# A change to a kernel

A Trainium2 kernel in raw Bass. Each change is traced through the code before it is run; then its result is given, and at the end why.

## The inputs

The reference program's inputs, by name, type and shape:

~~~text
x: float32 [16, 112, 256]
ctx_1024: float32 [16, 375, 256]
L0_attn_wq: float32 [256, 64]
L0_attn_bq: float32 [64]
L0_attn_wk: float32 [256, 64]
L0_attn_bk: float32 [64]
L0_attn_wv: float32 [256, 64]
L0_attn_bv: float32 [64]
L0_attn_wo: float32 [64, 256]
L0_attn_bo: float32 [256]
L0_xattn_Wqkv: float32 [256, 768]
L0_xattn_bqkv: float32 [768]
L0_xattn_Wqkv_aux: float32 [256, 768]
L0_xattn_bqkv_aux: float32 [768]
L0_xattn_Wo: float32 [256, 256]
L0_xattn_bo: float32 [256]
L0_xattn_g: float32 [16]
L0_ffn_W_exp: float32 [256, 1024]
L0_ffn_b_exp: float32 [1024]
L0_ffn_up_weights: float32 [10, 512, 2, 2]
L0_ffn_up_bias: float32 [1024]
L0_ffn_down_weights: float32 [10, 512, 2, 2]
L0_ffn_W_con: float32 [1024, 256]
L0_ffn_b_con: float32 [256]
L0_ffn_down_bias: float32 [256]
L1_attn_qkv_w: float32 [768, 256]
L1_attn_out_w: float32 [256, 256]
L1_xattn_W_q: float32 [256, 256]
L1_xattn_W_kv: float32 [256, 512]
L1_ffn_w_gate: float32 [704, 256]
L1_ffn_w_up: float32 [704, 256]
L1_ffn_w_down: float32 [256, 704]
~~~

## The kernel

This version passes the check below. Parts that the changes do not touch are left out, as marked.

~~~python
from contextlib import ExitStack
import concourse.bass as bass
from concourse import mybir
F32 = mybir.dt.float32
BF16 = mybir.dt.bfloat16
I32 = mybir.dt.int32
ACT = mybir.ActivationFunctionType
ALU = mybir.AluOpType
AX = mybir.AxisListType
B, T, D = 16, 112, 256
TC, KT = 375, 125
NK = TC // KT
KD = D // 128
G = 4
NG = B // G
H, HD = 16, 16
HS = 64
HID = 1024
NHT = HID // 128
# ... lines 20 to 30 left out
NORMS = {"a": 0, "x": NG, "f": 2 * NG, "r": 2 * NG + B, "c": 3 * NG + B, "m": 3 * NG + 2 * B}
# ... lines 32 to 38 left out
def bcast(ap, dim, n):
    shape = list(ap.shape)
    shape.insert(dim, n)
    return ap.unsqueeze(dim).broadcast_to(shape)
def build(nc, a, c, out):
    with ExitStack() as ctx:
        def sb(name, shape, dt=F32):
            return ctx.enter_context(nc.sbuf_tensor(name, shape, dt))
# ... lines 47 to 49 left out
        PS = ps("PS", [128, 4, 512])
        PT = ps("PT", [128, 2, 512])
        PO = ps("PO", [128, 2, 512])
        X = sb("X", [T, B, D])
# ... lines 54 to 64 stand in the diff
        a_bqk = sb("a_bqk", [HS, 2])
        a_bv = sb("a_bv", [T, HS])
        a_bo = sb("a_bo", [T, D])
        x_w = sb("x_w", [128, KD, 3 * D])
# ... lines 69 to 75 left out
        x_g = sb("x_g", [T, H])
        x_gate = sb("x_gate", [T, 2, H])
        x_gates = sb("x_gates", [T, KD, 2, 2, 4])
        pmask = sb("pmask", [128, 8])
        x_kb = sb("x_kb", [128, 2, KD, 2])
        x_qb = sb("x_qb", [128, KD, 2])
        f_up = sb("f_up", [128, KD, HID])
        f_down = sb("f_down", [128, NHT, D])
        f_hb = sb("f_hb", [128, NHT])
# ... lines 85 to 91 stand in the diff
        c_wv = sb("c_wv", [128, KD, D])
        m_raw = sb("m_raw", [128, NCH, CHB * BLK])
        m_wgu = (f_up[:, :, 0:FF], f_down[:].rearrange("p t d -> p (t d)")[:, 0:KD * FF].rearrange("p (k n) -> p k n", k=KD))
        m_wd = x_w[:].rearrange("p k n -> p (k n)").rearrange("p (t d) -> p t d", d=D)
# ... lines 96 to 101 left out
        xn = sb("xn", [T, G, D])
        xnT = sb("xnT", [128, KD, G * T])
        tick_v = sb("tick_v", [1, 3])
# ... lines 105 to 107 left out
        qT = sb("qT", [128, KD, 4 * T])
        kT = sb("kT", [128, KD, T + TC])
        vv = sb("vv", [KT, NK + 1, H, HD + 1])
        qm = sb("qm", [128, H, T])
        ctxn = sb("ctxn", [KT, NK, D])
        ctxT = sb("ctxT", [128, KD, TC])
        prob = sb("prob", [T, 2, 2, T + TC])
        probT = sb("probT", [KT, 2, NK + 1, T])
        negmax = sb("negmax", [T, H, 2])
        sums = sb("sums", [T, 2, 2, H])
        rden = sb("rden", [T, 2, H])
        o_main = sb("o_main", [T, H, HD])
        o_aux = sb("o_aux", [T, H, HD])
        oT = sb("oT", [128, KD, T])
# ... lines 122 to 128 stand in the diff
        vv_b = big[0:KT, o:o + (NK + 1) * H * (HD + 1)].rearrange("p (t h e) -> p t h e", t=NK + 1, h=H)
        o += (NK + 1) * H * (HD + 1)
        rms = big[:, 2 * NK * 8 * T:2 * NK * 8 * T + KD * (T + TC)].rearrange("p (k t) -> p k t", k=KD)
        def ln_vector(v, n, src, w, nb, dst=None):
            ln_measure(v, n, src, w, nb)
            ln_apply(v, n, src, w, nb, dst)
        def ln_measure(v, n, src, w, nb=1):
            for j in range(nb):
                last = v.bn_stats(stats[:, j, :], src(j))
            last.then_inc(s("ln_stats"), 1)
            v.wait_ge(s("ln_stats"), w + NORMS[n])
            v.memset(tick_v[:, 0:1], 0.0)
            for j in range(nb):
                last = v.bn_aggr(meanvar[:, j, :], stats[:, j, :])
            last.then_inc(s("ln_meanvar"), 1)
        def ln_apply(v, n, src, w, nb=1, dst=None):
            v.wait_ge(s("ln_rstd"), w + NORMS[n])
            for j in range(nb):
                last = v.tensor_scalar(dst(j) if dst else xn[:, j, :], src(j), meanvar[:, j, 0:1], rstd[:, j:j + 1],
                                       ALU.subtract, ALU.mult)
            last.then_inc(s("ln_xn"), 1)
        def ln_scalar(act, n, w, nb):
            act.wait_ge(s("ln_meanvar"), w + NORMS[n])
            act.activation(logvar[:, 0:nb], meanvar[:, 0:nb, 1], ACT.Ln,
                           bias=eps_ln[0:T, :]).then_inc(s("ln_logvar"), 1)
            act.wait_ge(s("ln_logvar"), w + NORMS[n])
            act.activation(rstd[:, 0:nb], logvar[:, 0:nb], ACT.Exp,
                           scale=-0.5).then_inc(s("ln_rstd"), 1)
        def ln_tensor(pe, count, nb, src=xn):
            pe.wait_ge(s("ln_xn"), count)
# ... lines 159 to 163 left out
        def ln_copy(act, n, w, nb):
            act.wait_ge(s("ln_tr"), w)
            act.activation(xnT[:, :, 0:nb * T], PS[:, 0:KD, 0:nb * T], ACT.Copy).then_inc(s("ln_xnT"), 1)
        def take_wait(gp, at=0):
            gp.tensor_tensor(tick_g[:, at:at + 1], tick_g[:, 3:4], tick_g[:, 4:5], ALU.add)
# ... lines 169 to 218 left out
        def p1_scalar(act):
            def body(g, w_next, w_last):
# ... lines 221 to 223 left out
                act.activation(qT[0:HS, 0, 0:G * T], PS[0:HS, 2, 0:G * T], ACT.Identity,
                               bias=a_bqk[:, 0:1]).then_inc(s("a_q"), 1)
                act.wait_ge(s("a_max"), w)
                for j in range(G):
                    last = act.activation(p1p[:, j, :], p1s[:, j, :], ACT.Exp, bias=negmax[:, j, 0:1],
                                          accum_out=sums[:, 0, 0, j:j + 1])
# ... lines 230 to 287 left out
        def rounds(engine, body):
            body(0, 1, True, False, False)
            body(1, 0, True, True, False)
            with engine.Fori(0, (B - 2) // 2, 1) as c:
                body(c * 2 + 2, 1, True, True, True)
                body(c * 2 + 3, 0, True, True, True)
            body(B, 1, False, True, True)
            body(B + 1, 0, False, False, True)
# ... lines 296 to 302 left out
        qm_flat = qm[:].rearrange("p h t -> p (h t)")
        qe = [qm_flat[:, i * KD * 2 * T:(i + 1) * KD * 2 * T].rearrange("p (m e t) -> p m e t", m=KD, e=2) for i in range(2)]
        oT2 = qm_flat[:, 8 * T:16 * T].rearrange("p (m j t) -> p m j t", m=KD, j=4)
        nm2 = prob[:].rearrange("p a b c -> p (a b c)")[:, 0:KD * 2 * 128].rearrange("p (m e r x) -> p m e r x", m=KD, e=2, r=4)
        rd2 = sums[:].rearrange("p a b h -> p (a b h)")[:, 0:16].rearrange("p (e w r) -> p e w r", e=2, w=2)
        F0, F1 = PT[:, 0, :], PT[:, 1, :]
        def has(b):
            return not isinstance(b, int) or 0 <= b < B
        def at_least(engine, name, n):
            if not isinstance(n, int) or n > 0:
                engine.wait_ge(s(name), n)
# ... lines 314 to 379 left out
            def maxima(b, m):
                for e in range(2):
                    last = pe.transpose(F1[:, e * T:(e + 1) * T], nm2[:, m, e, :, :].rearrange("p r x -> p (r x)"), ident[0:T, 0:T])
                last.then_inc(s("x_nt"), 1)
            def turned(b, m):
                at_least(pe, "x_oev", b * 2 + (m + 1))
                for j in range(4):
                    last = pe.transpose((F0, F1)[m][0:T, j * 128:(j + 1) * 128], oT2[:, m, j, :], ident[:])
                last.then_inc(s("x_tr"), 1)
# ... lines 389 to 542 left out
        def p2_vector(v):
            def maxima(r, i):
                m, e = i // 4, i // 2 % 2
                g = halves(i)[1][0]
                if not has(r):
                    return
                v.wait_ge(s("x_unit"), r * NU + (i + 1))
                for part, (lo, hi) in enumerate(((0, T), (T, T + TC))):
                    last = v.tensor_reduce(nm2[:, m, e, g:g + 2, 16 * (1 - e) + part], PS[0:T, g:g + 2, lo:hi], AX.X,
                                           ALU.max, negate=True)
                last.then_inc(s("x_max"), 1)
# ... lines 554 to 572 left out
            def body(r, par):
                vals = vals2[par]
# ... lines 575 to 669 left out
        def p3_scalar(act):
# ... lines 671 to 673 left out
            def hidden(g):
                act.preload_act_table(ACT.Gelu)
                for t in range(NHT):
                    act.wait_ge(s("f_hp"), g * NHT + (t + 1))
                    act.activation(hT[:, t, :], PS[:, t % 4, 0:G * T], ACT.Gelu,
                                   bias=f_hb[:, t:t + 1]).then_inc(s("f_h"), 1)
# ... lines 680 to 684 left out
        def p3_vector(v):
# ... lines 686 to 696 left out
            def body(g, norm_last):
                w = g + 1
                v.wait_ge(s("f_tr"), w + 1)
                v.tensor_copy(xnT[:], PT[:, :, 0:G * T]).then_inc(s("f_xnT"), 1)
                if norm_last:
                    norm(g - 1)
                    quantize_weights(g * 2 - 1)
                quantize_weights(g * 2)
                v.wait_ge(s("f_xb"), w)
                for j in range(G):
                    v.wait_ge(s("f_y"), g * G + (j + 1))
                    v.tensor_tensor(Xg[:, g, j, :], PO[0:T, j % 2, 0:D], Xg[:, g, j, :], ALU.add).then_inc(s("f_x"), 1)
            body(0, False)
            with v.Fori(1, NG, 1) as g:
                body(g, True)
            norm(NG - 1)
        def p3_gpsimd(gp):
            gp.wait_ge(s("x_xtr"), B)
            gp.sem_inc(s("f_tr"), 1)
            with gp.Fori(0, NG, 1) as g:
                w = g + 1
                gp.wait_ge(s("ln_xn"), g * G + (G + NORMS["f"]))
                gp.wait_ge(s("f_tr"), w)
# ... lines 720 to 893 stand in the diff
        oT5 = qm_flat[:, 8 * T:12 * T]
        prob5 = big[0:KT, 0:KD * NK * 8 * T].rearrange("p (n r q) -> p n r q", n=KD * NK, r=4)
        BANK_A, BANK_B = PT[:, 0, :], PT[:, 1, :]
        STEPS5 = ((0, 1), (2, 3), (4, 5))
        def p5_tensor(pe):
            def scores(q, k, j):
                for at, n in enumerate(STEPS5[j]):
                    m, t = n // NK, n % NK
                    for r in range(4):
                        rows = slice(32 * r, 32 * r + 32)
                        last = pe.matmul(PS[0:KT, r, at * 2 * T:(at + 1) * 2 * T], k[rows, m, T + t * KT:T + (t + 1) * KT],
                                         q[rows, m, :, :].rearrange("p e t -> p (e t)"), start=True, stop=True)
                last.then_inc(s("c_scores"), 1)
            def weighted(v, j):
                for n in STEPS5[j]:
                    m, t = n // NK, n % NK
                    for g in range(2):
                        for c in range(4):
                            at = (2 * m + g) * T
                            h = 4 * g + c
                            last = pe.matmul(PO[32 * c:32 * c + HD + 1, 0, at:at + T], v[:, t, 8 * m + h, :],
                                             prob5[:, n, h // 2, h % 2 * T:(h % 2 + 1) * T],
                                             start=n == 0 and g == 0, stop=t == NK - 1, skip_group_check=True)
                last.then_inc(s("c_pv"), 1)
# ... lines 918 to 931 left out
            def turned(r):
                pe.wait_ge(s("c_oT"), r - 1)
                for g in range(4):
                    last = pe.transpose(PO[0:T, 0, g * 128:(g + 1) * 128], oT5[:, g * T:(g + 1) * T], ident[:])
                last.then_inc(s("c_back"), 1)
# ... lines 937 to 962 left out
            def body(r, own, ins, heads, outs):
                q, k, v = in5[own]
                q2, k2, _ = in5[1 - own]
# ... lines 966 to 1004 left out
        def p5_scalar(act):
            def exponentials(r, j):
                act.wait_ge(s("c_scores"), (r - 1) * 3 + (j + 1))
                n = STEPS5[j][0]
                act.activation(prob5[:, n:n + 2, :, :], PS[0:KT, :, 0:4 * T].rearrange("p r (n q) -> p n r q", n=2),
                               ACT.Exp).then_inc(s("c_probs"), 1)
# ... lines 1011 to 1013 left out
            def norms(r, m):
                act.wait_ge(s("c_hs"), r * 2 + (m + 1))
                act.activation(rms[:, m, :], PH[:, 0:T + TC], ACT.Ln, scale=1.0 / HD, bias=eps_rms[:]).then_inc(s("c_ln"), 1)
                act.wait_ge(s("c_ln"), r * 2 + (m + 1))
                act.activation(rms[:, m, :], rms[:, m, :], ACT.Exp, scale=-0.5).then_inc(s("c_rs"), 1)
            def body(r, own, ins, heads, outs):
                if heads:
                    exponentials(r, 0)
                    exponentials(r, 1)
                if ins:
                    squares(r, 0)
                if outs:
                    ln_scalar(act, "m", r - 1, 1)
                if ins:
                    squares(r, 1)
                    norms(r, 0)
                    norms(r, 1)
                if heads:
                    exponentials(r, 2)
                    act.wait_ge(s("c_pv"), (r - 1) * 3 + 3)
# ... lines 1034 to 1041 stand in the diff
                o5 = PO[0:T, 0, :].rearrange("p (h e) -> p h e", h=H)
                v.reciprocal(rden[:, 0, :], o5[:, :, HD]).then_inc(s("c_o"), 1)
                v.wait_ge(s("c_o"), (r - 2) * 2 + 1)
                v.tensor_tensor(o_main[:], o5[:, :, 0:HD], bcast(rden[:, 0, :], 2, HD), ALU.mult).then_inc(s("c_o"), 1)
                v.wait_ge(s("c_o"), (r - 2) * 2 + 2)
                v.tensor_tensor(X[:, r - 2, :], o_main[:].rearrange("p h e -> p (h e)"), X[:, r - 2, :],
                                ALU.add).then_inc(s("c_x"), 1)
            def quantize_tokens(b):
                src = xnall[0:T, b, :].rearrange("p (n e) -> p n e", e=BLK)
                for k in range(NQX):
                    if k == 0:
                        v.wait_ge(s("ln_xn"), b + (1 + NORMS["m"]))
                        v.memset(tick_v[:, 2:3], 0.0)
# ... lines 1055 to 1058 left out
            def body(r, own, ins, heads, outs):
                _, k2, vals = in5[1 - own]
                if ins:
# ... lines 1062 to 1065 left out
                    v.tensor_copy(xnT[:, :, 0:T], PH[:, 0:KD * T].rearrange("p (k t) -> p k t", k=KD)).then_inc(s("c_xnT"), 1)
# ... lines 1067 to 1073 left out
                if ins:
                    for m in range(KD):
# ... lines 1076 to 1078 left out
                        bank = (BANK_A, BANK_B)[m]
                        v.tensor_tensor(qT[:, m, 0:T], bank[:, 0:T], rms[:, m, 0:T], ALU.mult).then_inc(s("c_q"), 1)
                        v.tensor_tensor(k2[:, m, T:T + TC], bank[:, T:T + TC], rms[:, m, T:T + TC], ALU.mult).then_inc(s("c_k"), 1)
                    v.wait_ge(s("c_vp"), r * 2 + 1)
                    v.tensor_copy(vals[:, 0:2, :, 0:HD], PH[0:KT, :].rearrange("p (t h e) -> p t h e", t=2, h=H)).then_inc(s("c_vals"), 1)
                    v.wait_ge(s("c_vp"), r * 2 + 2)
                    v.tensor_copy(vals[:, 2, :, 0:HD], BANK_A[0:KT, 0:D].rearrange("p (h e) -> p h e", h=H)).then_inc(s("c_vals"), 1)
            rounds(v, body)
        def p5_gpsimd(gp):
            def body(b, q, first=False):
                if not first:
                    gp.wait_ge(s("c_xtr"), b)
                    take_wait(gp)
                gp.tensor_copy(xn[:, 0, :], xnall[0:T, b, :]).then_inc(s("c_xs"), 1)
                for m in range(KD):
                    gp.wait_ge(s("c_q"), b * 2 + (m + 1))
                    gp.tensor_tensor(q[:, m, :, :], bcast(qT[:, m, 0:T], 1, 2), bcast(pmask[:, 2:4], 2, T),
                                     ALU.mult).then_inc(s("c_qm"), 1)
# ... lines 1097 to 1133 left out
        def p6_tensor(pe):
# ... lines 1135 to 1151 left out
            def turn(b):
# ... lines 1153 to 1167 left out
            def body(b, ahead=True):
                gate(b + 1)
                up(b + 1, 0)
                turn(b)
                up(b + 1, 1)
                if ahead:
                    tokens(b + 2)
                down(b)
# ... lines 1176 to 1185 left out
        def p6_scalar(act):
# ... lines 1187 to 1193 left out
            def turn(b):
# ... lines 1195 to 1199 left out
            def body(b, ahead=True):
                gate(b + 1)
                turn(b)
                if ahead:
                    act.wait_ge(s("m_u"), b * 2 + 4)
                    tokens(b + 2)
# ... lines 1206 to 1310 left out
        def fold_tensor(pe):
# ... lines 1312 to 1317 left out
            for n, k in enumerate(reversed(range(NS))):
# ... lines 1319 to 1321 left out
                for u in range(W2):
                    before = ident[:] if n == 0 else chain[:, u, :]
                    left, right = stages[n % 2][:, u, :], before
                    if k == 0 and u >= NHT:
                        left, right = right, left
# ... lines 1327 to 1355 left out
        def fold_vector(v):
            done = [0]
            def half(dst, src, i, k, width, which):
                pairs = [(lo, lo | 1 << k) for lo in range(NHT) if not lo >> k & 1]
                def coef(q, r, col):
                    at = 2 * r + col if i == 0 else 2 * col + r
# ... lines 1362 to 1396 left out
        def setup_loads_2(sp):
# ... lines 1398 to 1406 left out
            for dst, src in ((gu[:, 0:n // 128, :], gate[0:n].rearrange("(t p) d -> p t d", p=128)),
# ... lines 1408 to 1411 left out
                sp.dma_start(dst, src).then_inc(s("ld_d"), 16)
# ... lines 1413 to 1420 left out
        def p6_weights_tensor(pe):
            pe.wait_ge(s("m_wq"), NCH * NQX)
            pe.wait_ge(s("c_x"), B)
            for k in range(KD):
# ... lines 1425 to 1430 left out
                if k == 0:
                    for t in range(NTD):
                        n = min(128, FF - t * 128)
                        for m in range(2):
                            dst = (PT[0:n, t // 2, :] if t < 4 else PO[0:n, 0, :])[:, (t % 2) * D + m * 128:(t % 2) * D + (m + 1) * 128]
# ... lines 1436 to 1439 left out
        def p6_weights_scalar(act):
            for k in range(KD):
                act.wait_ge(s("m_wtr"), 2 * k + 1)
                for i in range(2):
                    last = act.activation(m_wgu[i][:, k, :], PS[:].rearrange("p b n -> p (b n)")[:, i * FF:(i + 1) * FF], ACT.Copy)
                last.then_inc(s("m_wcopy"), 1)
        def p6_weights_vector(v):
            v.wait_ge(s("m_wtr"), 2)
            v.tensor_copy(m_wd[:, 0:4, :], PT[:].rearrange("p b (t n) -> p (b t) n", n=D))
            v.tensor_copy(m_wd[:, 4, :], PO[:, 0, 0:D])
            v.tensor_copy(m_wd[0:64, 5, :], PO[0:64, 0, D:2 * D]).then_inc(s("m_wdcopy"), 1)
        def weights_vector(v):
            v.memset(vv[:, :, :, HD:HD + 1], 1.0).then_inc(s("consts2"), 1)
            v.wait_ge(s("consts2"), 1)
            v.wait_ge(s("r_wtr"), 1)
            for k in range(KD):
                v.tensor_copy(r_w[:, k, 0:512], PS[:, 2 * k, :])
                v.tensor_copy(r_w[:, k, 512:768], PS[:, 2 * k + 1, 0:256])
# ... lines 1458 to 1486 stand in the diff
            with nc.allow_non_contiguous_dma(reason="small biases, feature on partition"):
                sp.dma_start(X[:, 0:G, :], a["x"][0:G].rearrange("b t d -> t b d")).then_inc(s("ld_x0"), 16)
                for i, n in enumerate(("wq", "wk")):
                    sp.dma_start(a_wqk[:, :, i, :], a["L0_attn_" + n].rearrange("(k p) h -> p k h", p=128)).then_inc(s("ld_a"), 16)
# ... lines 1491 to 1496 left out
                sp.dma_start(X[:, G:B, :], a["x"][G:B].rearrange("b t d -> t b d")).then_inc(s("ld_x"), 16)
# ... lines 1498 to 1513 left out
            for lo, hi in OUT:
                sp.wait_ge(s("m_x"), hi + 1)
                sp.dma_start(out[lo:hi].rearrange("b t d -> t b d"), X[:, lo:hi, :]).then_inc(s("stored"), 16)
            sp.wait_ge(s("stored"), 16 * len(OUT))
        @block.gpsimd
# ... lines 1519 to 1528 stand in the diff
            gp.wait_ge(s("ld_w"), 16 * NW)
            gp.wait_ge(s("ld_f"), 16 * NF)
            gp.tensor_tensor(f_bo[:], f_bo[:], f_bd[:], ALU.add).then_inc(s("f_bias"), 1)
            p2_gpsimd(gp)
# ... lines 1533 to 1538 left out
        def _(act):
            act.wait_ge(s("ld_a"), 16 * 8)
            act.wait_ge(s("consts"), 3)
            act.preload_act_table_set("natural_log_exp_and_others")
            p1_scalar(act)
            act.wait_ge(s("ld_w"), 16 * NW)
            act.activation(x_gate[:, 1, :], x_g[:], ACT.Exp, scale=-1.0).then_inc(s("gate_exp"), 1)
# ... lines 1546 to 1554 left out
        def _(v):
            v.memset(eps_ln[:], LN_EPS).then_inc(s("consts"), 1)
            v.memset(eps_rms[:], RMS_EPS).then_inc(s("consts"), 1)
            v.memset(PT[:], 0.0).then_inc(s("consts"), 1)
            v.wait_ge(s("ld_x0"), 16)
# ... lines 1560 to 1566 stand in the diff
            weights_vector(v)
            v.wait_ge(s("gate_exp"), 1)
            v.tensor_scalar(x_gate[:, 1, :], x_gate[:, 1, :], 1.0, None, ALU.add).then_inc(s("gate"), 1)
            v.wait_ge(s("gate"), 1)
            v.reciprocal(x_gate[:, 1, :], x_gate[:, 1, :]).then_inc(s("gate"), 1)
            v.wait_ge(s("gate"), 2)
            v.tensor_scalar(x_gate[:, 0, :], x_gate[:, 1, :], -1.0, 1.0, ALU.mult, ALU.add).then_inc(s("gate"), 1)
# ... lines 1574 to 1580 left out
            v.wait_ge(s("r_x"), B)
# ... lines 1582 to 1586 left out
        def _(pe):
            pe.wait_ge(s("ld_a"), 16 * 8)
            pe.wait_ge(s("ld_c"), 16 * NCONST)
            pe.wait_ge(s("consts"), 5)
# ... lines 1591 to 1593 left out
            pe.wait_ge(s("ld_w"), 16 * NW)
# ... lines 1595 to 1600 left out
def constants():
    import numpy as np
    c = {}
    c["ident"] = np.eye(128, dtype=np.float32)
# ... lines 1605 to 1619 stand in the diff
        perm[p, k, 0, p & ~(1 << k)] = 1
        perm[p, k, 1, p | (1 << k)] = 1
        sel[((p >> (k + 1)) << k) + (p & ((1 << k) - 1)), k, (p >> k) & 1, p] = 1
    c["perm"], c["pair_sel"] = perm, sel
    return c
def kernel(**inputs):
# ... lines 1626 to 1630 left out
    arrays, args, consts = {}, {}, {}
    for name, value in inputs.items():
        v = _np.ascontiguousarray(value)
        arrays[f"in_{name}"] = v
        args[name] = nc.dram_tensor(f"in_{name}", v.shape, _mybir.dt.from_np(v.dtype), kind="ExternalInput").ap()
    for name, v in constants().items():
        arrays[f"const_{name}"] = v
        consts[name] = nc.dram_tensor(f"const_{name}", v.shape, _mybir.dt.from_np(v.dtype), kind="ExternalInput").ap()
# ... lines 1639 to 1642 left out
~~~

## The check

Each version is built for the chip and then run in the instruction-level simulator with its race detector on. The run must end, and the outputs must be finite and agree with the reference within bounds. A version can fail by a data race, a semaphore race, a deadlock, NaN or inf, wrong values, a read of memory that it has not written, or a refusal by the build. The simulator fills memory that was never written with NaN and refuses most reads of bytes that still belong to an earlier tile. The race detector takes semaphore waits and drains, with what follows from them, as order. Queue order serves between TensorE's matmuls and transposes, except in the row-tile case below; on another engine it does not order a compute instruction's write after an earlier compute instruction's read, whatever the distance. It also counts as data races, when nothing orders them, two engines on one PSUM bank and 32-partition quadrant, reads included; two matmuls from different row tiles of one tiling mode into one bank and quadrant; and two Pool instructions in which different Q7 cores both read or both write the same 16 partitions, the cores being counted from each operand's start partition. A wait on an engine's compute instruction covers its earlier compute instructions. Most reads of SBUF or PSUM bytes last written under another tensor's name are refused, padding included.

## Change 1, to the kernel above

~~~diff
--- before.py
+++ after.py
@@ -54,11 +54,9 @@
         ident = sb("ident", [128, 128])
         identb = sb("identb", [T, T], BF16)
         causal = sb("causal", [T, T])
-        causal4 = sb("causal4", [T, 4, T], BF16)
-        headmask = sb("headmask", [128, 8])
+        causalb = sb("causalb", [T, T], BF16)
         headsum = sb("headsum", [128, 128])
-        cosq = sb("cosq", [128, T])
-        sinq = sb("sinq", [128, T])
+        rope = sb("rope", [T, 2, HD])
         a_wqk = sb("a_wqk", [128, KD, 2, HS])
         a_wv = sb("a_wv", [128, KD, HS])
         a_wo = sb("a_wo", [HS, D])
@@ -85,7 +83,6 @@
         f_bo = sb("f_bo", [T, D])
         f_bd = sb("f_bd", [T, D])
         r_w = sb("r_w", [128, KD, 3 * D])
-        r_wr = sb("r_wr", [128, KD, 2 * D])
         r_wo = sb("r_wo", [128, KD, D])
         c_wq = sb("c_wq", [128, KD, D])
         c_wk = sb("c_wk", [128, KD, D])
@@ -122,7 +119,6 @@
         xnall = sb("xnall", [128, B, D])
         big = sb("big", [128, 9232])
         o = 2 * NK * 8 * T
-        qm_b = big[:, o:o + H * T].rearrange("p (h t) -> p h t", h=H)
         o += H * T
         kT_b = big[:, o:o + KD * (T + TC)].rearrange("p (k t) -> p k t", k=KD)
         o += KD * (T + TC)
@@ -720,174 +716,202 @@
                 take_wait(gp)
                 gp.tensor_copy(xn[:], xnallg[:, g, :, :]).then_inc(s("f_xs"), 1)
                 gp.tensor_tensor(Xg[:, g, :, :], Xg[:, g, :, :], bcast(f_bo[:], 1, G), ALU.add).then_inc(s("f_xb"), 1)
-        NQ = H // 4
-        prob4 = prob[:].rearrange("p s e c -> p s (e c)")[:, :, 0:4 * T]
-        probT4 = probT[:].rearrange("p s t q -> p s (t q)")
-        def fills4(r, f):
-            if isinstance(r, int) and r >= B:
-                return B * 4 + 2 * (r - B) + (1 if f == 0 else 2)
-            return r * 4 + (f + 1)
-        def by_half(gp, n, b, q):
-            for m in range(KD):
-                gp.wait_ge(s(n + "_q"), b * 2 + (m + 1))
-                gp.tensor_tensor(q[:, m * 8:(m + 1) * 8, :], bcast(qT[:, m, 0:T], 1, 8),
-                                 bcast(headmask[:], 2, T), ALU.mult).then_inc(s(n + "_qm"), 1)
+        at = 0
+        prob4 = big[0:T, at:at + H * T].rearrange("p (g j q) -> p g j q", g=4, j=4)
+        at += H * T
+        turned4 = big[0:T, at:at + 2 * D]
+        at += 2 * D
+        rot = big[0:T, at:at + 4 * D].rearrange("p (w n) -> p w n", w=2)
+        at += 4 * D
+        oT4 = big[:, at:at + 4 * T]
+        q4, k4 = [[qm_flat[:, (2 * i + w) * 4 * T:(2 * i + w + 1) * 4 * T].rearrange("p (m e t) -> p m e t", m=KD, e=2)
+                   for i in range(2)] for w in range(2)]
+        vals4 = (vv, vv_b)
+        IN4, TURN4, SUM4, MIX4 = PT[:, 0, :], PT[:, 1, :], PO[:, 0, :], PO[:, 1, :]
+        def rounds4(engine, body):
+            for r in range(-2, 4):
+                body(r, r % 2)
+            with engine.Fori(0, (B - 6) // 2, 1) as c:
+                body(c * 2 + 4, 0)
+                body(c * 2 + 5, 1)
+            for r in range(B - 2, B + 2):
+                body(r, r % 2)
         def p4_tensor(pe):
-            def scores(q, k, i):
-                pe.matmul(PS[0:T, i % 2, 0:4 * T], identb[:], causal4[:].rearrange("p h k -> p (h k)"),
-                          start=True, stop=False, skip_group_check=True)
-                for e in range(4):
-                    h = 4 * i + e
-                    last = pe.matmul(PS[0:T, i % 2, e * T:(e + 1) * T], q[:, h, :], k[:, h // 8, 0:T],
-                                     start=False, stop=e == 3, skip_group_check=True)
-                last.then_inc(s("r_scores"), 1)
-            def fill(r, f, ins, outs):
-                if not ins and (not outs or f not in (0, 3)):
-                    return
-                if not (isinstance(r, int) and r == 0 and f == 0) and (f < 2 or not ins):
-                    pe.wait_ge(s("r_empty"), fills4(r, f) - 1)
-                if f == 0 and ins:
-                    pe.wait_ge(s("r_xs"), r + 1)
+            def masked(left, right, turn):
+                for g in range(4):
+                    mask, eye = bcast(causalb[:], 1, 4), bcast(identb[:], 1, 4)
+                    pe.matmul(PS[0:T, g, 0:4 * T].rearrange("p (j n) -> p j n", j=4), causalb[:] if turn else identb[:],
+                              eye if turn else mask, start=True, stop=False, skip_group_check=True)
+                for m in range(KD):
+                    for e in range(2):
+                        j = 2 * m + e
+                        for g in range(4):
+                            rows = slice(32 * g, 32 * g + 32)
+                            last = pe.matmul(PS[0:T, g, j * T:(j + 1) * T], left[rows, m, e, :], right[rows, m, e, :],
+                                             start=False, stop=j == 3, skip_group_check=True)
+                return last
+            def weighted(vals):
+                for m in range(KD):
+                    for e in range(2):
+                        j = 2 * m + e
+                        for g in range(4):
+                            last = pe.matmul(SUM4[32 * g:32 * g + HD + 1, j * T:(j + 1) * T], vals[0:T, NK, 8 * m + 2 * g + e, :],
+                                             prob4[:, g, j, :], start=True, stop=True)
+                last.then_inc(s("r_pv"), 1)
+            def turned():
+                for j in range(4):
+                    last = pe.transpose(TURN4[0:T, j * 128:(j + 1) * 128], oT4[:, j * T:(j + 1) * T], ident[:])
+                last.then_inc(s("r_tr"), 1)
+            def body(r, par):
+                if has(r - 1):
+                    at_least(pe, "r_shift", r)
+                    masked(k4[1 - par], q4[1 - par], True).then_inc(s("r_st"), 1)
+                if has(r):
+                    at_least(pe, "r_kt_out", r + 1)
+                if has(r - 2):
+                    at_least(pe, "r_oev", r - 1)
+                    if not has(r):
+                        pe.wait_ge(s("r_kt_out"), B)
+                    turned()
+                if has(r + 1):
+                    at_least(pe, "r_xnT", r + 2)
                     for k in range(KD):
-                        last = pe.transpose(PS[:, 2, k * T:(k + 1) * T], xn[:, 0, k * 128:(k + 1) * 128], ident[0:T, 0:T])
-                if f == 0 and outs:
-                    pe.wait_ge(s("r_o"), (r - 2) * 2 + 2)
+                        last = pe.matmul(IN4[0:T, 0:2 * D], xnT[:, k, 0:T], r_w[:, k, 0:2 * D], start=k == 0, stop=k == KD - 1)
+                    last.then_inc(s("r_qk"), 1)
+                if has(r - 1):
+                    at_least(pe, "r_probs", r)
+                if has(r):
+                    masked(q4[par], k4[par], False).then_inc(s("r_s"), 1)
+                if has(r - 1):
+                    at_least(pe, "r_x", r - 2)
+                    at_least(pe, "r_vals", r)
+                    weighted(vals4[1 - par])
+                if has(r + 1):
+                    at_least(pe, "r_oTc", r - 2)
                     for k in range(KD):
-                        last = pe.transpose(PS[:, 2, (KD + k) * T:(KD + k + 1) * T],
-                                            o_main[:].rearrange("p h e -> p (h e)")[:, k * 128:(k + 1) * 128],
+                        last = pe.matmul(MIX4[0:T, 0:D], xnT[:, k, 0:T], r_w[:, k, 2 * D:3 * D], start=k == 0, stop=k == KD - 1)
+                    last.then_inc(s("r_vp"), 1)
+                if has(r):
+                    at_least(pe, "r_max", r + 1)
+                    for j in range(4):
+                        last = pe.transpose(IN4[:, j * T:(j + 1) * T], nm2[:, j // 2, j % 2, :, :].rearrange("p r x -> p (r x)"),
                                             ident[0:T, 0:T])
-                if f in (1, 2):
-                    for j, wt in enumerate((r_w, r_wr)):
-                        for m in range(KD):
-                            c0 = (f - 1) * D + m * 128
-                            for k in range(KD):
-                                last = pe.matmul(PS[:, 1 + f, (KD * j + m) * T:(KD * j + m + 1) * T],
-                                                 wt[:, k, c0:c0 + 128], xnT[:, k, 0:T], start=k == 0, stop=k == KD - 1)
-                if f == 3 and ins:
+                    last.then_inc(s("r_nt"), 1)
+                if has(r - 2):
+                    at_least(pe, "r_o", (r - 2) * 2 + 2)
+                    at_least(pe, "r_vals", r + 2 if has(r + 1) else B)
                     for k in range(KD):
-                        last = pe.matmul(PH[0:T, 0:D], xnT[:, k, 0:T], r_w[:, k, 2 * D:3 * D],
-                                         start=k == 0, stop=k == KD - 1)
-                if f == 3 and outs:
+                        last = pe.transpose(MIX4[:, k * T:(k + 1) * T], o_main[:].rearrange("p h e -> p (h e)")[:, k * 128:(k + 1) * 128],
+                                            ident[0:T, 0:T])
+                    last.then_inc(s("r_otr"), 1)
+                if has(r + 2):
+                    at_least(pe, "r_xs", r + 3)
+                    if has(r + 1):
+                        at_least(pe, "r_vals", r + 2)
                     for k in range(KD):
-                        last = pe.matmul(PH[0:T, D:2 * D], oT[:, k, :], r_wo[:, k, :], start=k == 0, stop=k == KD - 1)
-                last.then_inc(s("r_fill"), 1)
-            def body(r, own, ins, heads, outs):
-                q, k, v = heads_in[own]
-                q2, k2, _ = heads_in[1 - own]
-                for i in range(NQ):
-                    if heads:
-                        pe.wait_ge(s("r_probs"), (r - 1) * NQ + (i + 1))
-                        for e in range(4):
-                            last = pe.transpose(PT[0:T, i % 2, e * T:(e + 1) * T], prob4[:, i % 2, e * T:(e + 1) * T],
-                                                ident[0:T, 0:T])
-                        last.then_inc(s("r_ptr"), 1)
-                        if i + 2 < NQ:
-                            if i == 0:
-                                pe.wait_ge(s("r_qm"), (r - 1) * 2 + 2)
-                            scores(q, k, i + 2)
-                        if i == 0 and outs:
-                            pe.wait_ge(s("r_o"), (r - 2) * 2 + 2)
-                        pe.wait_ge(s("r_pT"), (r - 1) * NQ + (i + 1))
-                        for e in range(4):
-                            h = 4 * i + e
-                            last = pe.matmul(PO[0:T, 0, h * HD:(h + 1) * HD], probT4[0:T, i % 2, e * T:(e + 1) * T],
-                                             v[0:T, NK, h, 0:HD], start=True, stop=True)
-                        last.then_inc(s("r_pv"), 1)
-                    for f in ((0,), (1, 2), (3,), ())[i]:
-                        fill(r, f, ins, outs)
-                if ins:
-                    pe.wait_ge(s("r_qm"), r * 2 + 1)
-                    pe.wait_ge(s("r_empty"), r * 4 + 4)
-                    scores(q2, k2, 0)
-                    scores(q2, k2, 1)
-            rounds(pe, body)
+                        last = pe.transpose(MIX4[:, (KD + k) * T:(KD + k + 1) * T], xn[:, 0, k * 128:(k + 1) * 128], ident[0:T, 0:T])
+                    last.then_inc(s("r_xtr"), 1)
+                if has(r + 1):
+                    at_least(pe, "r_rope", (r + 1) * 2 + 2)
+                    at_least(pe, "r_o", (r - 2) * 2 + 2)
+                    for j in range(4):
+                        last = pe.transpose(TURN4[:, j * T:(j + 1) * T], turned4[:, j * 128:(j + 1) * 128], ident[0:T, 0:T])
+                    last.then_inc(s("r_kt"), 1)
+                if has(r - 2):
+                    at_least(pe, "r_oTc", r - 1)
+                    at_least(pe, "r_oev", r if has(r - 1) else B)
+                    for k in range(KD):
+                        last = pe.matmul(SUM4[0:T, 0:D], oT[:, k, :], r_wo[:, k, :], start=k == 0, stop=k == KD - 1)
+                    last.then_inc(s("r_op"), 1)
+            pe.wait_ge(s("r_ones"), 1)
+            rounds4(pe, body)
         def p4_scalar(act):
-            def body(r, own, ins, heads, outs):
-                for i in range(NQ if heads else 0):
-                    at = (r - 1) * NQ + (i + 1)
-                    act.wait_ge(s("r_max"), at)
-                    for e in range(4):
-                        h = 4 * i + e
-                        last = act.activation(prob4[:, i % 2, e * T:(e + 1) * T], PS[0:T, i % 2, e * T:(e + 1) * T],
-                                              ACT.Exp, bias=negmax[:, h, 0:1], accum_out=sums[:, own, 0, h:h + 1])
-                    last.then_inc(s("r_probs"), 1)
-                    act.wait_ge(s("r_ptr"), at)
-                    act.activation(probT4[0:T, i % 2, :], PT[0:T, i % 2, 0:4 * T], ACT.Copy).then_inc(s("r_pT"), 1)
-                if outs:
-                    ln_scalar(act, "c", r - 1, 1)
-            rounds(act, body)
+            def body(r, par):
+                if has(r - 1):
+                    act.wait_ge(s("r_st"), r)
+                    act.activation(prob4.rearrange("p g j q -> p g (j q)"), PS[0:T, :, 0:4 * T], ACT.Exp).then_inc(s("r_probs"), 1)
+                if has(r - 3):
+                    ln_scalar(act, "c", r - 2, 1)
+                if has(r - 1):
+                    act.wait_ge(s("r_pv"), r)
+                    act.activation(oT4, SUM4[:, 0:4 * T], ACT.Copy).then_inc(s("r_oev"), 1)
+                if has(r + 1):
+                    act.wait_ge(s("r_vp"), r + 2)
+                    act.activation(vals4[1 - par][0:T, NK, :, 0:HD], MIX4[0:T, 0:D].rearrange("p (h e) -> p h e", h=H),
+                                   ACT.Copy).then_inc(s("r_vals"), 1)
+                if has(r + 2):
+                    act.wait_ge(s("r_xtr"), r + 3)
+                if has(r - 2):
+                    act.wait_ge(s("r_otr"), r - 1)
+                    act.activation(oT[:].rearrange("p k t -> p (k t)"), MIX4[:, 0:KD * T], ACT.Copy).then_inc(s("r_oTc"), 1)
+                if has(r + 2):
+                    act.activation(xnT[:, :, 0:T], MIX4[:, KD * T:2 * KD * T].rearrange("p (k t) -> p k t", k=KD),
+                                   ACT.Copy).then_inc(s("r_xnT"), 1)
+                if has(r + 1):
+                    act.wait_ge(s("r_kt"), r + 2)
+                    for e in range(2):
+                        act.activation(q4[1 - par][:, :, e, :], TURN4[:, 0:2 * T].rearrange("p (m t) -> p m t", m=KD), ACT.Copy,
+                                       scale=pmask[:, 2 + e:3 + e])
+                        last = act.activation(k4[1 - par][:, :, e, :], TURN4[:, 2 * T:4 * T].rearrange("p (m t) -> p m t", m=KD),
+                                              ACT.Identity, scale=pmask[:, e:e + 1], bias=pmask[:, 4 + e:5 + e])
+                    last.then_inc(s("r_kt_out"), 1)
+            rounds4(act, body)
+            ln_scalar(act, "c", B, 1)
         def p4_vector(v):
-            def maxima(r, i):
-                v.wait_ge(s("r_scores"), (r - 1) * NQ + (i + 1))
-                v.tensor_reduce(negmax[:, 4 * i:4 * i + 4, 0], PS[0:T, i % 2, 0:4 * T].rearrange("p (h k) -> p h k", h=4),
-                                AX.X, ALU.max, negate=True).then_inc(s("r_max"), 1)
-            def outputs(r, which):
-                v.wait_ge(s("r_probs"), (r - 1) * NQ)
-                v.reciprocal(rden[:, 0, :], sums[:, which, 0, :]).then_inc(s("r_o"), 1)
-                v.wait_ge(s("r_o"), (r - 2) * 2 + 1)
-                v.wait_ge(s("r_pv"), (r - 1) * NQ)
-                v.tensor_tensor(o_main[:], PO[0:T, 0, 0:D].rearrange("p (h e) -> p h e", h=H),
-                                bcast(rden[:, 0, :], 2, HD), ALU.mult).then_inc(s("r_o"), 1)
-            def empty(r, f, k2, vals, ins, outs):
-                if not ins and (not outs or f not in (0, 3)):
-                    return
-                v.wait_ge(s("r_fill"), fills4(r, f))
-                if f == 0 and ins:
-                    last = v.tensor_copy(xnT[:, :, 0:T], PS[:, 2, 0:KD * T].rearrange("p (k t) -> p k t", k=KD))
-                if f == 0 and outs:
-                    last = v.tensor_copy(oT[:].rearrange("p k t -> p (k t)"), PS[:, 2, KD * T:2 * KD * T])
-                if f in (1, 2):
-                    for j, table in enumerate((cosq, sinq)):
-                        last = v.tensor_tensor(rot[:, j, 2 * f - 2:2 * f, :],
-                                               PS[:, 1 + f, j * KD * T:(j + 1) * KD * T].rearrange("p (m t) -> p m t", m=KD),
-                                               bcast(table[:], 1, KD), ALU.mult)
-                    last.then_inc(s("r_rot"), 1)
-                    v.wait_ge(s("r_rot"), r * 2 + f)
-                    if f == 1 and not (isinstance(r, int) and r == 0):
-                        v.wait_ge(s("r_qm"), r * 2)
-                    if f == 1:
-                        v.tensor_tensor(qT[:, :, 0:T], rot[:, 0, 0:2, :], rot[:, 1, 0:2, :], ALU.add).then_inc(s("r_q"), 2)
-                        last = v.memset(tick_v[:, 0:1], 0.0)
-                    else:
-                        last = v.tensor_tensor(k2[:, :, 0:T], rot[:, 0, 2:4, :], rot[:, 1, 2:4, :], ALU.add)
-                if f == 3 and ins:
-                    last = v.tensor_copy(vals[0:T, NK, :, 0:HD], PH[0:T, 0:D].rearrange("p (h e) -> p h e", h=H))
-                if f == 3 and outs:
-                    v.tensor_tensor(X[:, r - 2, :], PH[0:T, D:2 * D], X[:, r - 2, :], ALU.add).then_inc(s("r_x"), 1)
-                    last = v.memset(tick_v[:, 0:1], 0.0)
-                last.then_inc(s("r_empty"), 1)
-            def body(r, own, ins, heads, outs):
-                _, k2, vals = heads_in[1 - own]
-                if outs:
-                    outputs(r, 1 - own)
-                for i in range(NQ):
-                    if heads and i + 2 < NQ:
-                        maxima(r, i + 2)
-                    for f in ((0,), (1, 2), (3,), ())[i]:
-                        empty(r, f, k2, vals, ins, outs)
-                    if outs and i == 2:
-                        v.wait_ge(s("r_x"), r - 1)
-                        v.memset(tick_v[:, 1:2], 0.0)
-                        ln_measure(v, "c", lambda j: X[:, r - 2, :], r - 1)
-                if ins:
-                    maxima(r + 1, 0)
-                    maxima(r + 1, 1)
-                if outs:
-                    ln_apply(v, "c", lambda j: X[:, r - 2, :], r - 1, dst=lambda j: xnall[0:T, r - 2, :])
-            rounds(v, body)
+            def outputs(b):
+                v.wait_ge(s("r_tr"), b + 1)
+                bank = TURN4[0:T, :].rearrange("p (m e g x) -> p m e g x", m=KD, e=2, g=4)
+                rd = rden[:, 0, :].rearrange("p (m e g) -> p m e g", m=KD, e=2)
+                v.reciprocal(rden[:, 0, :], TURN4[0:T, :].rearrange("p (h x) -> p h x", h=H)[:, :, HD]).then_inc(s("r_o"), 1)
+                v.wait_ge(s("r_o"), b * 2 + 1)
+                for m in range(KD):
+                    last = v.tensor_tensor(o_main[:, 8 * m:8 * m + 8, :].rearrange("p (g e) d -> p e g d", e=2), bank[:, m, :, :, 0:HD],
+                                           bcast(rd[:, m, :, :], 3, HD), ALU.mult)
+                last.then_inc(s("r_o"), 1)
+            def body(r, par):
+                if has(r - 2):
+                    outputs(r - 2)
+                if has(r + 1):
+                    v.wait_ge(s("r_qk"), r + 2)
+                    pairs = IN4[0:T, 0:2 * D].rearrange("p (h i w) -> p h i w", i=HD // 2, w=2)
+                    sines = rope[:, 1, :].rearrange("p (i w) -> p i w", w=2)
+                    swapped = rot[:, 1, :].rearrange("p (h i w) -> p h i w", i=HD // 2, w=2)
+                    v.tensor_tensor(rot[:, 0, :].rearrange("p (h d) -> p h d", d=HD), IN4[0:T, 0:2 * D].rearrange("p (h d) -> p h d", d=HD),
+                                    bcast(rope[:, 0, :], 1, 2 * H), ALU.mult)
+                    for w in range(2):
+                        last = v.tensor_tensor(swapped[:, :, :, w], pairs[:, :, :, 1 - w], bcast(sines[:, :, w], 1, 2 * H), ALU.mult)
+                    last.then_inc(s("r_rope"), 1)
+                    v.wait_ge(s("r_rope"), (r + 1) * 2 + 1)
+                    v.tensor_tensor(turned4, rot[:, 0, :], rot[:, 1, :], ALU.add).then_inc(s("r_rope"), 1)
+                if has(r - 3):
+                    ln_apply(v, "c", lambda j: X[:, r - 3, :], r - 2, dst=lambda j: xnall[0:T, r - 3, :])
+                if has(r):
+                    v.wait_ge(s("r_s"), r + 1)
+                    for e in range(2):
+                        last = v.tensor_reduce(nm2[:, :, e, :, 16 * (1 - e)].rearrange("p m r -> p r m"),
+                                               PS[0:T, :, 0:4 * T].rearrange("p r (m e k) -> p r m e k", m=KD, e=2)[:, :, :, e, :],
+                                               AX.X, ALU.max, negate=True)
+                    last.then_inc(s("r_max"), 1)
+                    v.wait_ge(s("r_nt"), r + 1)
+                    q = q4[par].rearrange("p m e t -> p (m e t)")
+                    v.tensor_tensor(q, IN4[:, 0:4 * T], q, ALU.add).then_inc(s("r_shift"), 1)
+                if has(r - 2):
+                    v.wait_ge(s("r_op"), r - 1)
+                    v.tensor_tensor(X[:, r - 2, :], SUM4[0:T, 0:D], X[:, r - 2, :], ALU.add).then_inc(s("r_x"), 1)
+                    v.wait_ge(s("r_x"), r - 1)
+                    v.memset(tick_v[:, 1:2], 0.0)
+                    ln_measure(v, "c", lambda j: X[:, r - 2, :], r - 1)
+            v.memset(vv_b[:, :, :, HD:HD + 1], 1.0).then_inc(s("r_ones"), 1)
+            v.wait_ge(s("r_ones"), 1)
+            rounds4(v, body)
+            ln_apply(v, "c", lambda j: X[:, B - 1, :], B, dst=lambda j: xnall[0:T, B - 1, :])
         def p4_gpsimd(gp):
-            def body(b, q, first=False):
-                if not first:
-                    gp.wait_ge(s("r_fill"), (b - 1) * 4 + 1)
-                    take_wait(gp)
+            gp.wait_ge(s("ln_xn"), NORMS["c"])
+            gp.tensor_copy(xn[:, 0, :], xnall[0:T, 0, :]).then_inc(s("r_xs"), 1)
+            with gp.Fori(1, B, 1) as b:
+                gp.wait_ge(s("r_xtr"), b)
+                take_wait(gp)
                 gp.tensor_copy(xn[:, 0, :], xnall[0:T, b, :]).then_inc(s("r_xs"), 1)
-                by_half(gp, "r", b, q)
-            gp.wait_ge(s("ln_xn"), NORMS["c"])
-            body(0, heads_in[0][0], True)
-            with gp.Fori(1, B - 1, 2) as b:
-                body(b, heads_in[1][0])
-                body(b + 1, heads_in[0][0])
-            body(B - 1, heads_in[1][0])
         qm_flat = qm[:].rearrange("p h t -> p (h t)")
         q5 = [qm_flat[:, i * KD * 2 * T:(i + 1) * KD * 2 * T].rearrange("p (m e t) -> p m e t", m=KD, e=2) for i in range(2)]
         in5 = ((q5[0], kT, vv), (q5[1], kT_b, vv_b))
@@ -1034,8 +1058,7 @@
                     act.activation(oT5, PO[:, 0, 0:4 * T], ACT.Copy).then_inc(s("c_oT"), 1)
             rounds(act, body)
         def p5_vector(v):
-            v.memset(PO[:, 0, :], 0.0)
-            v.memset(vv_b[:, :, :, HD:HD + 1], 1.0).then_inc(s("c_ones"), 1)
+            v.memset(PO[:, 0, :], 0.0).then_inc(s("c_ones"), 1)
             v.wait_ge(s("c_ones"), 1)
             def outputs(r):
                 v.wait_ge(s("c_back"), r - 1)
@@ -1458,29 +1481,22 @@
                 last = v.tensor_copy(r_wo[:, k, :], PS[:, 2 * k + 1, 256:512])
             last.then_inc(s("r_wcopy"), 1)
             v.wait_ge(s("r_wcopy"), 1)
-            for k in range(KD):
-                pairs = r_w[:, k, 0:512].rearrange("p (n e) -> p n e", e=2)
-                turned = r_wr[:, k, :].rearrange("p (n e) -> p n e", e=2)
-                v.tensor_scalar(turned[:, :, 0], pairs[:, :, 1], -1.0, None, ALU.mult)
-                v.tensor_copy(turned[:, :, 1], pairs[:, :, 0])
             v.wait_ge(s("ld_r"), 64)
             v.tensor_copy(c_wk[:], raw_kv[:].rearrange("p k (n e) -> p k n e", e=2)[:, :, :, 0])
             v.tensor_copy(c_wv[:], raw_kv[:].rearrange("p k (n e) -> p k n e", e=2)[:, :, :, 1]).then_inc(s("w_done"), 1)
             v.wait_ge(s("ld_d"), 16 * 5)
             v.memset(m_flat[:, 3 * FF * D // 128:], 0.0).then_inc(s("w_done"), 1)
-        heads_in = ((qm, kT, vv), (qm_b, kT_b, vv_b))
         PH = PO[:, 1, :]
         Xg = X[:].rearrange("p (g j) d -> p g j d", j=G)
         xnallg = xnall[0:T].rearrange("p (g j) d -> p g j d", j=G)
         hT = big[:, 0:NHT * G * T].rearrange("p (t q) -> p t q", t=NHT)
-        rot = big[:, 0:2 * 4 * T].rearrange("p (r i t) -> p r i t", r=2, i=4)
         sq = sb("sq", [128, KD, T + TC])
         p1v = sb("p1v", [T, G, HS])[:]
         p1s = sb("p1s", [T, G, T])[:]
         p1p = sb("p1p", [T, G, T])
         p1pT = sb("p1pT", [T, G * T])[:]
         p1z = sb("p1z", [HS, G * T])[:]
-        NCONST, NW = 7, 10
+        NCONST, NW = 5, 10
         block = ctx.enter_context(nc.Block())
         @block.sync
         def _(sp):
@@ -1519,10 +1535,9 @@
         def _(gp):
             gp.memset(tick_g[:], 0.0).then_inc(s("tick"), 1)
             gp.wait_ge(s("tick"), 1)
-            for t, n in ((pmask, "pmask"), (ident, "ident"), (causal, "causal"), (headmask, "headmask"), (headsum, "headsum")):
+            for t, n in ((pmask, "pmask"), (ident, "ident"), (causal, "causal"), (headsum, "headsum")):
                 gp.dma_start(t[:], c[n]).then_inc(s("ld_c"), 16)
-            gp.dma_start(cosq[:], c["cos"]).then_inc(s("ld_c"), 16)
-            gp.dma_start(sinq[:], c["sin"]).then_inc(s("ld_c"), 16)
+            gp.dma_start(rope[:], c["rope"]).then_inc(s("ld_c"), 16)
             gp.wait_ge(s("ld_a"), 16 * 8)
             gp.wait_ge(s("ld_c"), 16 * NCONST)
             p1_gpsimd(gp)
@@ -1560,7 +1575,7 @@
             v.wait_ge(s("ld_a"), 16 * 8)
             v.wait_ge(s("ld_c"), 16 * NCONST)
             v.tensor_copy(identb[:], ident[0:T, 0:T]).then_inc(s("consts"), 1)
-            v.tensor_scalar(causal4[:], bcast(causal[:], 1, 4), 1e19, None, ALU.mult).then_inc(s("consts"), 1)
+            v.tensor_scalar(causalb[:], causal[:], 1e19, None, ALU.mult).then_inc(s("consts"), 1)
             p1_vector(v)
             v.wait_ge(s("a_x"), NG)
             fold_vector(v)
@@ -1605,15 +1620,15 @@
     up = np.triu(np.ones((T, T), np.float32), 1)
     c["causal"] = up * np.float32(-1e11)
     head = np.arange(128) // HD
-    c["headmask"] = (head[:, None] == np.arange(8)[None, :]).astype(np.float32) * np.float32(HD ** -0.5)
     own = (head[:, None] % 2 == np.arange(2)[None, :]).astype(np.float32)
     mark = [(np.arange(128)[:, None] % 32 == 16 * (1 - np.arange(2)[None, :]) + w).astype(np.float32) for w in range(2)]
     c["pmask"] = np.concatenate([own, own * np.float32(HD ** -0.5), *mark], 1)
     c["headsum"] = (head[:, None] == head[None, :]).astype(np.float32)
     freq = 1.0 / np.float32(10000.0) ** (np.arange(0, HD, 2, dtype=np.float32) / np.float32(HD))
     angle = np.outer(np.arange(T, dtype=np.float32), freq.astype(np.float32)).astype(np.float32)
-    rows = angle.T[(np.arange(128) % HD) % (HD // 2)]
-    c["cos"], c["sin"] = np.cos(rows).astype(np.float32), np.sin(rows).astype(np.float32)
+    wide = angle[:, np.arange(HD) % (HD // 2)]
+    sign = np.where(np.arange(HD) % 2 == 0, -1, 1).astype(np.float32)
+    c["rope"] = np.stack([np.cos(wide), np.sin(wide) * sign], 1).astype(np.float32)
     p = np.arange(128)
     perm, sel = np.zeros((128, 7, 2, 128), np.float32), np.zeros((64, 7, 2, 128), np.float32)
     for k in range(7):
~~~

### Trace

1. The diff in order.
   - Tensors: `causal4`, `headmask`, `cosq`, `sinq`, `r_wr` and `qm_b` go; `causalb` [T,T] and `rope` [T,2,16] come.
   - Phase 4 is rewritten: `prob4`, `turned4`, `rot`, `oT4` in `big`; `q4`, `k4` in `qm_flat`; banks IN4, TURN4 (PT 0, 1), SUM4, MIX4 (PO 0, 1), PS 0-3; `rounds4`; new semaphores `r_*`.
   - `p5_vector` drops the `vv_b` memset, and `c_ones` moves to the PO memset.
   - `weights_vector` loses the `r_wr` block. NCONST goes 7 to 5. The loads, `causalb` and the `rope` constant change.

2. Constants. Loads are pmask, ident, causal, headsum and rope, five, equal to NCONST. `consts` still gets 3+1+1=5. `np.stack` of two [112,16] on axis 1 gives [112,2,16]. Even d has −sin and reads `pairs[...,1-w]`, so x0·cos − x1·sin. Odd d has +sin. Both use frequency d%8, as the removed tables did.

3. Layout of `big`. prob4 0-1792, turned4 to 2304, rot to 3328, oT4 to 3776. `vv_b` starts at 5376+1792+974=8142 and ends at 9230 of 9232. No overlap. The last reader of `hT` (0-3584) is PE in phase 3; the vector writes rot only after `r_qk`, later in PE order. q4 takes 0-4T and 8T-12T, k4 4T-8T and 12T-16T of 16T.

4. Rounds: −2..3, then 4..13 (five trips), then 14..17. `-1 % 2` is 1, so round −1 fills buffer 0 for batch 0, and round 0 reads `q4[0]`. The end is r=17: `r-2`=15, `r-3`=14, then the extra `ln_scalar(B)` and `ln_apply` serve batch 15.

5. Do the masked scores accumulate correctly? Per bank g the mask matmul with `start=True` covers columns 0-447, and sixteen matmuls follow with start False, K=32 rows at 32g, always bank g. So different 32-row tiles never share a bank. The full-height mask matmul is another tiling mode, and its rows overlap those tiles. Turned: sum over k of causalb[k,key]·eye[k,query] gives causal[query,key], right for [key,query]. The Trainium skill says matmuls complete in program order, so the increment on the last is enough.

6. Max shift. `nm2[:, m, e, g, 16*(1-e)]` transposes to partition 32g+16(1−e), block j=2m+e. k4's bias `pmask[:,4+e]` is 1 exactly there; q4 is 0 there at first. Does the phase 2 entry at +1 leak? k4 is zero at that row, so finite stale data adds nothing. prob is no longer overwritten by probabilities, so the remaining `nm2` entries stay as phase 2 left them. Their initialisation is in left-out lines; phase 2 transposes the same 128 columns.

7. PS in round r. `r_shift>=r` follows the vector's max of r−1, then the turned product. `r_probs>=r` precedes the plain product. `r_s` leads to max. ACT and vector never read PS together. prob4 rewrite at r+1: ACT waited `r_pv>=r`. Closed.

8. IN4. The qk write at r follows `r_shift>=r`. At r=0, which has no such wait, round −1 had `r_rope>=2`. The nt transposes follow `r_max`, issued after the rope reads. Closed.

9. TURN4. `turned()` follows `r_kt_out>=r+1`, or B in the tail. The vector reads after `r_tr`. The kt transposes wait for `r_o>=(r-2)*2+2`; at r=1 the value is 0 with nothing to protect. ACT reads after `r_kt`.

10. MIX4. The vp write follows `r_oTc>=r-2` and `r_xnT>=r+2`. otr and xtr follow `r_vals`. Could ACT read the otr half while PE writes the xtr half of the bank? `act.wait_ge(s("r_xtr"), r + 3)` stands before the oT copy, so no. In the tail, has(r+2) is false and PE writes no xtr.

11. SUM4. `weighted` follows `r_oev>=r-1` and `r_x>=r-2`; the output projection follows `r_oev>=r`, or B. The ACT copy reads all 128 partitions, while weighted writes 17 of each 32 and the projection rows 0-111, columns 0-255. Who wrote row 120, or row 20 at column 300? Phase 2 and the folds are left out, so this remains a residual risk. Those rows become columns x=17..31 of TURN4, which no one reads.

12. Values. Head 8m+2g+e matches rows 32g+16e of q. The reciprocal walks h as (m e g), as does `rd`, and `o_main` as (g e) turned to e g. The ones column: `vv` from weights_vector, `vv_b` from the new memset with PE waiting `r_ones`. ACT writes only 0:HD, so phase 5 still finds the ones. ACT refills `vals4[1-par]` after `r_pv` and `r_vp`, behind weighted's read.

13. Vector against itself. rot at r=0 is rewritten after `r_qk>=2`, behind PE's `r_rope>=2` wait. turned4 is likewise behind r_kt in PE order. o_main is rewritten after `r_tr`, which follows the previous otr. meanvar in `ln_measure` follows the `r_x` wait, covering `ln_apply`, also at r=16, 17 where max is absent. rden is covered by the same wait.

14. Norm counts. measure(r−2) uses w=r−1, scalar(r−3) at the next round w=r−2, apply w=r−2. rstd is overwritten only after the next meanvar, issued after apply.

15. Deadlock? A middle round, r=5. PE needs r_shift 5, r_oev 4, r_kt_out 6 and r_xnT 7, all from round 4. Exp gives r_probs 5; `ln_scalar` needs measure(2) from the vector's round 4, which needs r_op 3 from PE's round 4. The vector then passes outputs, rope and apply to max. xtr needs r_xs 8, and gp needs r_xtr 7. ACT's `r_xtr` wait needs r_max, not oTc. `r_op` needs oTc 4. No cycle. The first rounds wait only for xs 1, xnT 1, qk 1, rope 2, kt 1.

16. Phase border. Formerly gp ended behind `r_q` waits; now its last copy follows `r_xtr>=15`, and phase 5's first copy of xn must follow the sixteenth xtr. Its call line is left out. The PO memset follows the vector's waits on `r_op` and the final `ln_rstd`, which cover ACT's last PO reads.

17. Operands. Each vector operation takes at most one PSUM input. The reduce input is [T,4,2,T], output [T,4,2]. ACT takes [128,1] scales, which the Trainium skill allows regardless of the table. Matmul N is at most 512.

18. No fault is established. The riskiest access is the shared MIX4 bank, closed by ACT's `r_xtr` wait; the residual doubt is unwritten rows of SUM4 and the left-out phase borders. The forecast is a pass.

Verdict before the run: it passes the check (chance of passing: 77 in 100).

### Result

The version passed the check. It also gave the right result on a Trainium2 chip.

## Why change 1 passed

A near version read memory that it had not written, or went out of bounds:

~~~text
RuntimeError: Attempt to read data for sbuf tensor big (id: 71) accessed memory that's partially uninitialized
~~~

From that version to this one:

~~~diff
--- before.py
+++ after.py
@@ -730,10 +730,10 @@
         IN4, TURN4, SUM4, MIX4 = PT[:, 0, :], PT[:, 1, :], PO[:, 0, :], PO[:, 1, :]
         def rounds4(engine, body):
-            for r in range(-2, 3):
+            for r in range(-2, 4):
                 body(r, r % 2)
-            with engine.Fori(0, (B - 4) // 2, 1) as c:
-                body(c * 2 + 3, 1)
+            with engine.Fori(0, (B - 6) // 2, 1) as c:
                 body(c * 2 + 4, 0)
-            for r in range(B - 1, B + 2):
+                body(c * 2 + 5, 1)
+            for r in range(B - 2, B + 2):
                 body(r, r % 2)
         def p4_tensor(pe):
@@ -824,4 +824,5 @@
                         last = pe.matmul(SUM4[0:T, 0:D], oT[:, k, :], r_wo[:, k, :], start=k == 0, stop=k == KD - 1)
                     last.then_inc(s("r_op"), 1)
+            pe.wait_ge(s("r_ones"), 1)
             rounds4(pe, body)
         def p4_scalar(act):
@@ -901,4 +902,6 @@
                     v.memset(tick_v[:, 1:2], 0.0)
                     ln_measure(v, "c", lambda j: X[:, r - 2, :], r - 1)
+            v.memset(vv_b[:, :, :, HD:HD + 1], 1.0).then_inc(s("r_ones"), 1)
+            v.wait_ge(s("r_ones"), 1)
             rounds4(v, body)
             ln_apply(v, "c", lambda j: X[:, B - 1, :], B, dst=lambda j: xnall[0:T, B - 1, :])
@@ -1056,6 +1059,5 @@
             rounds(act, body)
         def p5_vector(v):
-            v.memset(PO[:, 0, :], 0.0)
-            v.memset(vv_b[:, :, :, HD:HD + 1], 1.0).then_inc(s("c_ones"), 1)
+            v.memset(PO[:, 0, :], 0.0).then_inc(s("c_ones"), 1)
             v.wait_ge(s("c_ones"), 1)
             def outputs(r):
~~~

`weighted` takes `vals[0:T, NK, 8 * m + 2 * g + e, :]`, all 17 columns, because the last one produces the softmax sum. ACT writes only `0:HD`. The removed phase 4 read `v[0:T, NK, h, 0:HD]`, 16 columns, and took its sums from `accum_out`. A ones column in `vv_b` was therefore needed only from phase 5.

`vv` gets its ones in `weights_vector`. `vv_b` is a view of `big`, floats 8142 to 9230, and gets them from `v.memset(vv_b[:, :, :, HD:HD + 1], 1.0).then_inc(s("r_ones"), 1)`. PE's `pe.wait_ge(s("r_ones"), 1)` before `rounds4` orders that write ahead of every `weighted`.

In the near version this memset stood in `p5_vector`, and phase 4 had no `r_ones` wait. Round 1 uses `vals4[0]`, which is `vv`. Round 2 is the first to use `vals4[1]`, which is `vv_b`: 16 columns written by ACT and the 17th never written. The message says `big` was "partially uninitialized". It names no instruction, so the round 2 matmul is the likely reader.

The near version also differs in `rounds4`: its loop covers rounds 3 to 14, and inside a loop `has(r + 2)` is always true. Round 14 would make PE wait for `r_xs` 17, while gpsimd gives 16. That is a second fault, a deadlock, which the message does not report. The new bounds end the loop at round 13.

The deciding rule is the check's: a version can fail by a read of memory that it has not written. On a chip the near version would likely have used stale bytes as the weights of the softmax sum, and then hung in round 14 (not run). This version passed the check and gave the right result on a Trainium2 chip.

The trace in hindsight. The forecast was right. Step 12 decided it: the ones column of `vv_b` comes from the new memset with PE waiting on `r_ones`, and ACT leaves it alone. It did not say that round 2 is the first reader.

Step 15 is false in "The first rounds wait only for xs 1, xnT 1, qk 1, rope 2, kt 1": up to the end of round −1 the engines also wait for `r_ones` 1, `r_xtr` 1 and 2, `r_vp` 1, `r_vals` 1, `r_rope` 1 and `r_xs` 2. All of these are met, so no deadlock follows. Step 5 is loose in its count: sixteen matmuls follow the masks in all, four in each bank. Its conclusion stands.

Steps 6, 11 and 16 rested on left-out lines. The clean run settles, for the check, that the `nm2` entries and the unused SUM4 rows were written before they were read and that the phase borders hold.

To carry over. When a change widens an operand slice from `0:HD` to the whole row, or begins using a helper column in an earlier phase, find who writes that column in each of the alternating buffers, and which wait puts the write before the first read.
